# Wavelet image tokens through two attention layers, experts and a routed MLP

A Trainium2 kernel in raw Bass, and a series of changes to it. Each change is traced through the code, then its result is given.

The kernel holds 64 image pairs on 128 partitions and takes them through a wavelet tokenizer, a linear attention layer, an expert layer, a distance attention layer and a routed MLP. Each engine runs its own program, and hand-written semaphores order the engines against each other. The first attention layer has `G8` = 8 turns: gpsimd copies eight pairs of `xn` into `xs8`, the tensor engine multiplies them, and the scalar and vector engines empty PSUM and add the output into `h`. The last loop has `G4 // 2` = 8 turns with two halves `b`: gpsimd fills `xs5` and `hb`, the tensor engine carries `xs5` through the MLP, the vector engine adds `hb` into `fin`, and the sync engine sends `fin` to `out`. Each of these buffers is reused every turn, so semaphore counts computed from the turn index keep a new write behind the old reads.

## The inputs

The reference program's inputs, by name, type and shape:

~~~text
x: float32 [128, 1, 64, 64]
L0_tok_W: float32 [7, 64]
L0_tok_b: float32 [64]
L0_attn_Wk: float32 [64, 64]
L0_attn_bk: float32 [64]
L0_attn_Wq: float32 [64, 64]
L0_attn_bq: float32 [64]
L0_attn_Wv: float32 [64, 64]
L0_attn_bv: float32 [64]
L0_attn_Wr: float32 [64, 64]
L0_attn_br: float32 [64]
L0_ffn_gate_w: float32 [64, 16]
L0_ffn_gate_b: float32 [16]
L0_ffn_w1: float32 [16, 64, 128]
L0_ffn_w2: float32 [16, 64, 128]
L0_ffn_w3: float32 [16, 128, 64]
L1_attn_wqv_w: float32 [1536, 64]
L1_attn_wqv_b: float32 [1536]
L1_attn_wk: float32 [8, 64]
L1_attn_fanin_w: float32 [64, 64]
L1_attn_fanin_b: float32 [64]
L1_ffn_route_id: int32 [64]
L1_ffn_Wi: float32 [128, 64]
L1_ffn_bi: float32 [128]
L1_ffn_Wr: float32 [2, 16, 128, 128]
L1_ffn_br: float32 [2, 16, 128]
L1_ffn_Ws: float32 [2, 1, 128, 128]
L1_ffn_bs: float32 [2, 1, 128]
L1_ffn_Wo: float32 [64, 128]
L1_ffn_bo: float32 [64]
~~~

## The kernel

This version passes the check below. Parts that the changes do not touch are left out, as marked.

~~~python
from contextlib import ExitStack
import numpy as np
import concourse.bass as bass
from concourse import mybir
F32 = mybir.dt.float32
F16 = mybir.dt.float16
I32 = mybir.dt.int32
ALU = mybir.AluOpType
ACT = mybir.ActivationFunctionType
AX = mybir.AxisListType
P = 128
IMGS = 128
S = 64
D = 64
PAIRS = IMGS // 2
HEADS = 8
EXPERTS = 16
HID = 128
EPS = 1e-5
G4 = PAIRS // 4
G8 = PAIRS // 8
W_SCALE = 64.0
LO_SCALE = 2048.0
KA = 96
QK = HEADS * D
def haar_rows(n):
    lo, hi = np.zeros((n // 2, n)), np.zeros((n // 2, n))
    for k in range(n // 2):
        lo[k, 2 * k] = lo[k, 2 * k + 1] = hi[k, 2 * k] = np.sqrt(0.5)
        hi[k, 2 * k + 1] = -np.sqrt(0.5)
    return lo, hi
def resize_rows(n, to=8):
    scale = n / to
    centre = (np.arange(to) + 0.5) * scale - 0.5
    w = np.maximum(0.0, 1.0 - np.abs(centre[:, None] - np.arange(n)[None, :]) / scale)
    return w / w.sum(1, keepdims=True)
def wavelet_operators():
    l1, h1 = haar_rows(64)
    l2, h2 = haar_rows(32)
    return np.stack([resize_rows(16) @ l2 @ l1, resize_rows(16) @ h2 @ l1, resize_rows(32) @ l1, resize_rows(32) @ h1])
MAPS = [(0, 0), (1, 0), (0, 1), (1, 1), (3, 2), (2, 3), (3, 3)]
def constants():
# ... lines 43 to 67 left out
def build(nc, a, out, scratch):
    with ExitStack() as ctx:
        def sb(name, shape, dt=F32):
            return ctx.enter_context(nc.sbuf_tensor(name, shape, dt))
        def sem(name):
            return ctx.enter_context(nc.semaphore(name))
# ... lines 74 to 149 left out
        hm = big[:, 0:3072].rearrange("p (l a n) -> p l a n", l=3, a=2)
        hb = big[:, 3072:3584].rearrange("p (a n) -> p a n", a=2)
        fin = big[:, 3584:4096].rearrange("p (a n) -> p a n", a=2)
        pp = ctx.enter_context(nc.psum_tensor("pp", [P, 8, 512], F32))
        ps = [pp[:, i, :] for i in range(8)]
# ... lines 155 to 161 left out
        rowed_sb = sem("rowed_sb")
        tok_ps = sem("tok_ps")
        tok_sb = sem("tok_sb")
        tok_out = sem("tok_out")
        h_in = sem("h_in")
        ln_step = [sem(f"ln_step{k}") for k in range(4)]
        ln_sd = [sem(f"ln_sd{k}") for k in range(4)]
        xn_ready = [sem(f"xn_ready{k}") for k in range(4)]
        h_ready = [sem(f"h_ready{k}") for k in range(4)]
        x_all = big2[:, 0:PAIRS * D].rearrange("p (n j) -> p n j", j=64)
        tok_rows = big[:].rearrange("p (u n) -> p u n", u=8)
        B = {n: sem("b_" + n) for n in (
            "xs", "xs_free", "k_ps", "k_sb", "kmax", "kcen", "kexp", "ksum", "krec", "qv_ps", "qv_sb", "qmax", "qcen",
            "qexp", "qsum", "qrec", "qnorm", "kT_ps", "kT_sb", "qT_ps", "qT_sb", "ctx_ps", "ctx_sb", "att_ps", "att_sb",
            "out_ps", "out_sb")}
        moe_in = sem("moe_in")
        w12_in = sem("w12_in")
        w12_ready = sem("w12_ready")
        pads = sem("pads")
        C = {n: sem("c_" + n) for n in (
            "xs", "xT_ps", "xT_sb", "xh", "xl", "logit_ps", "logit_sb", "gate", "gap", "tanh", "disp",
            "h1_ps", "h2_ps", "silu", "hid", "y_ps", "yw", "acc", "sum")}
        l1_in = sem("l1_in")
        X = {n: sem("d_" + n) for n in (
            "xs", "xT_ps", "xT_sb", "xTq", "q_ps", "qh", "qd", "ql", "kf", "kh", "kd", "kl", "tb0", "tb1",
            "diff", "red", "exp", "attn", "z", "z1", "zr", "attk", "attq_ps", "attq", "o_ps", "sig", "den", "rden", "y",
            "yT_ps", "yT", "fan_ps", "hx", "sum", "vb_ps", "vb", "vf_ps", "vf")}
        mlp_in = sem("mlp_in")
        wc_ready = sem("wc_ready")
        M = {n: sem("e_" + n) for n in (
            "xs", "xT_ps", "xT", "h0_ps", "h0", "sel0", "sel1", "h1_ps", "h1", "h2_ps", "h2", "o_ps", "hb", "fin", "out")}
        block = ctx.enter_context(nc.Block())
        def layernorm_dve(dve, k):
            step = ln_step[k]
            total, mean, var, sd, r, t = (stat[:, n, :] for n in range(6))
            x = xn[:, 0:PAIRS, :]
            sq = big[:].rearrange("p (n d) -> p n d", d=D)
            dve.tensor_reduce(total, h[:], AX.X, ALU.add).then_inc(step, 1)
            dve.wait_ge(step, 1)
            dve.tensor_scalar(mean, total, 1.0 / D, None, ALU.mult).then_inc(step, 1)
            dve.wait_ge(step, 2)
            dve.tensor_tensor(x, h[:], mean.unsqueeze(2).to_broadcast([P, PAIRS, D]), ALU.subtract).then_inc(step, 1)
            dve.wait_ge(step, 3)
            dve.tensor_tensor(sq, x, x, ALU.mult).then_inc(step, 1)
            dve.wait_ge(step, 4)
            dve.tensor_reduce(total, sq, AX.X, ALU.add).then_inc(step, 1)
            dve.wait_ge(step, 5)
            dve.tensor_scalar(var, total, 1.0 / D, EPS, ALU.mult, ALU.add).then_inc(step, 1)
            dve.wait_ge(ln_sd[k], 1)
            dve.reciprocal(r, sd).then_inc(step, 1)
            dve.wait_ge(step, 7)
            dve.tensor_tensor(t, r, r, ALU.mult).then_inc(step, 1)
            dve.wait_ge(step, 8)
            dve.tensor_tensor(t, t, var, ALU.mult).then_inc(step, 1)
            dve.wait_ge(step, 9)
            dve.tensor_scalar(t, t, -0.5, 1.5, ALU.mult, ALU.add).then_inc(step, 1)
            dve.wait_ge(step, 10)
            dve.tensor_tensor(r, r, t, ALU.mult).then_inc(step, 1)
            dve.wait_ge(step, 11)
            dve.tensor_tensor(x, x, r.unsqueeze(2).to_broadcast([P, PAIRS, D]), ALU.mult).then_inc(xn_ready[k], 1)
        def layernorm_act(act, k):
            act.wait_ge(ln_step[k], 6)
            nc.scalar.activation(stat[:, 3, :], stat[:, 2, :], ACT.Sqrt).then_inc(ln_sd[k], 1)
        ATTN_IN = 16 * 18
        MOE_IN = 16 * 5
        L1_IN = 16 * 6
        MLP_IN = 16 * 6
        PADS = 14
        def ACC(_, g, k):
            return 15 * g + 2 * k + 1 if k >= 0 else 15 * (g - 1) + 2 * (k + 8) + 1
        w12_f = big2[:, 0:PAIRS * D].rearrange("p (w e n) -> p w e n", w=2, e=EXPERTS)
        @block.sync
        def _(sp):
# ... lines 235 to 278 left out
            def fill_blocks(made, b):
                for kind in range(2):
                    for part in range(2):
                        ready = (("qh", 1), ("ql", 1), ("kh", 1), ("kl", 1))[2 * kind + part]
                        if b == 0:
                            sp.wait_ge(X[ready[0]], made)
                        for half in range(2):
                            src = qk[64 * b + 32 * half:64 * b + 32 * half + 32, kind, part, :]
                            to = slice(64 * kind + 32 * part, 64 * kind + 32 * part + 32)
                            dst = blocks[to, b, :, half, :] if kind == 0 else blocks[to, b, half, :, :]
                            sp.dma_start(dst, src.unsqueeze(1).to_broadcast([32, 2, QK])).then_inc(X[f"tb{b}"], 16)
            def spread(p, b):
                sp.wait_ge(X["exp"], 2 * p + b + 1)
                for j in range(2):
                    for x in range(4):
                        sp.dma_start(attn[64 * b + 32 * j:64 * b + 32 * j + 32, 16 * x:16 * x + 16, :].rearrange("p s h -> p (s h)"),
                                     expd[32 * x:32 * x + 32, b, P * j:P * j + P]).then_inc(X["attn"], 16)
            def pair(made, first):
                p = made - 2
                if not first:
                    sp.wait_ge(X["diff"], 32 * p)
                    fill_blocks(None, 1)
                sp.wait_ge(X["diff"], 32 * p + 16)
                fill_blocks(made, 0)
                spread(p, 0)
                spread(p, 1)
            fill_blocks(1, 0)
            fill_blocks(1, 1)
            pair(2, True)
            with sp.Fori(3, PAIRS + 2) as made:
                pair(made, False)
            sp.wait_ge(X["attn"], 16 * 16 * PAIRS)
            sp.wait_ge(X["tb0"], 16 * 8 * (PAIRS + 1))
            with sp.Fori(0, G4 // 2) as i:
                for b in range(2):
                    sp.wait_ge(M["fin"], 2 * i + b + 1)
                    sp.dma_start(out.rearrange("(p b) s d -> (b s) p d", b=2)[:, bass.ds(8 * i + 4 * b, 4), :],
                                 fin[:, b, :].rearrange("p (n d) -> p n d", d=D)).then_inc(M["out"], 16)
            sp.wait_ge(M["out"], 16 * G4)
        @block.tensor
        def _(pe):
            pe.wait_ge(tok_in, 16 * 4)
            for o in range(2):
                for c in range(8):
                    mm = pe.matmul(ps[6 + o][:, 64 * c:64 * c + 64], c_cols[:, o, c, :], tok_w[:], start=True, stop=True)
                mm.then_inc(mapw_ps, 1)
            def rows_of(u):
                pe.wait_ge(x_in[u], 16)
                for q in range(16):
                    for high in range(2):
                        mm = pe.matmul(ps[u][64 * high:64 * high + 64, 32 * q:32 * q + 32], x_all[:, 16 * u + q, :],
                                       c_rows[:, 32 * high:32 * high + 32], start=True, stop=True)
                mm.then_inc(rowed_ps, 1)
            def columns_of(u):
                if u == 0:
                    pe.wait_ge(mapw_sb, 2)
                pe.wait_ge(rowed_sb, u // 2 + 1)
                if u >= 2:
                    pe.wait_ge(tok_sb, u - 1)
                for o in range(2):
                    mm = pe.matmul(ps[4 + u % 2], rowed[:, o, 8 * u:8 * u + 8, :].rearrange("p q r -> p (q r)"),
                                   mapw[:, o, :], start=(o == 0), stop=(o == 1))
                mm.then_inc(tok_ps, 1)
            rows_of(0)
            for u in range(4):
                if u < 3:
                    rows_of(u + 1)
                columns_of(2 * u)
                columns_of(2 * u + 1)
            pe.wait_ge(attn_in, ATTN_IN)
            with pe.Fori(0, G8) as g:
                pe.wait_ge(B["xs"], g + 1)
                pe.matmul(ps[0], wk_bd[:], xs8[:], start=True, stop=True).then_inc(B["k_ps"], 1)
                for u in range(4):
                    mm = pe.matmul(ps[1 + u // 2][:, 256 * (u % 2):256 * (u % 2) + 256], xs8[:, P * u:P * u + P],
                                   wqv_bd[:].rearrange("p a b -> p (a b)"), start=True, stop=True)
                    if u % 2:
                        mm.then_inc(B["qv_ps"], 1)
                pe.wait_ge(B["kexp"], g + 1)
                for u in range(4):
                    mm = pe.transpose(ps[3][:, P * u:P * u + P], kexp[:, 2 * u:2 * u + 2, :].rearrange("p a b -> p (a b)"),
                                      ident[:])
                mm.then_inc(B["kT_ps"], 1)
                pe.wait_ge(B["qnorm"], g + 1)
                for u in range(4):
                    mm = pe.transpose(ps[4][:, P * u:P * u + P], qv[:, u, 0, :], ident[:])
                mm.then_inc(B["qT_ps"], 1)
                pe.wait_ge(B["kT_sb"], 2 * g + 2)
                for j in range(8):
                    mm = pe.matmul(ps[5 + j // 4][:, P * (j % 4):P * (j % 4) + P], kT[:, j % 2, j // 2, :], qv[:, j // 2, 1, :],
                                   start=True, stop=True)
                    if j % 4 == 3:
                        mm.then_inc(B["ctx_ps"], 1)
                pe.wait_ge(B["qT_sb"], g + 1)
                pe.wait_ge(B["ctx_sb"], g + 1)
                for j in range(8):
                    mm = pe.matmul(ps[7][:, 64 * j:64 * j + 64], ctx_bd[:, j, :], qT[:, 64 * j:64 * j + 64],
                                   start=True, stop=True)
                mm.then_inc(B["att_ps"], 1)
                pe.wait_ge(B["att_sb"], g + 1)
                pe.matmul(ps[0], wr_bd[:], att_sb[:], start=True, stop=True).then_inc(B["out_ps"], 1)
                pe.wait_ge(B["out_sb"], g + 1)
            pe.wait_ge(moe_in, MOE_IN)
            pe.wait_ge(w12_ready, 2)
            pe.wait_ge(pads, PADS)
            def moe_turn(g):
                pe.wait_ge(C["xs"], g + 1)
                for j in range(4):
                    m = D if j else P
                    mm = pe.transpose(ps[6][0:m, P * j:P * j + P], xs4[:, D * j:D * j + m], ident[:])
                mm.then_inc(C["xT_ps"], 1)
            def moe_gate(g):
                pe.wait_ge(C["xT_sb"], g + 1)
                for j in range(4):
                    mm = pe.matmul(ps[7][:, 16 * j:16 * j + 16], xT4[:, P * j:P * j + P], gate[:], start=True, stop=True)
                mm.then_inc(C["logit_ps"], 1)
            def moe_down(g, e, first):
                k = e // 2
                pe.wait_ge(C["hid"], 16 * g + e + 1)
                if e % 2 == 0 and not (first and k < 2):
                    pe.wait_ge(C["yw"], 8 * g + k - 1)
                for j in range(4):
                    mm = pe.matmul(ps[4 + k % 2][:, 256 * (e % 2) + D * j:256 * (e % 2) + D * j + D],
                                   hid[:, e % 2, P * j:P * j + P], w3[:, e, :], start=True, stop=True)
                mm.then_inc(C["y_ps"], 1)
            def moe_group(g, b, first):
                pe.wait_ge(C["xh"], g + 1)
                pe.wait_ge(C["xl"], g + 1)
                for e in range(EXPERTS):
                    if not (first and e < 2):
                        pe.wait_ge(C["silu"], 16 * g + e - 1)
                    for n, done in enumerate(("h1_ps", "h2_ps")):
                        if n and not (first and e < 2):
                            pe.wait_ge(C["hid"], 16 * g + e - 1)
# ... lines 413 to 430 left out
            def turn(p):
                pe.wait_ge(X["xs"], p + 1)
                pe.transpose(ps[4][:, 0:P], xs1[:], ident[:]).then_inc(X["xT_ps"], 1)
            def queries(p):
                pe.wait_ge(X["xTq"], 2 * p + 2)
                pe.matmul(ps[5], xTq[:], wqv[:, 0:QK], start=True, stop=True).then_inc(X["q_ps"], 1)
            def values_b(p, b):
                pe.wait_ge(X["qd"], p + 1)
                pe.wait_ge(X["xT_sb"], p + 1)
                pe.matmul(ps[5], xT1[:, b, :], wqv[:, 2 * QK:3 * QK], start=True, stop=True).then_inc(X["vb_ps"], 1)
            def values_f(p, b, image, odd, first):
                if image == 0 and odd == 0 and not first:
                    pe.wait_ge(X["attq"], p - 1)
                w = wqv[:, QK:2 * QK].rearrange("k (n o d) -> k n o d", o=2, d=D)[:, :, odd, :]
                mm = pe.matmul(ps[6][64 * odd:64 * odd + 64, 256 * image:256 * image + 256], xT1[:, b, 64 * image:64 * image + 64],
                               w, start=True, stop=True)
                if image and odd:
                    mm.then_inc(X["vf_ps"], 1)
            def turn_attn(p):
                pe.wait_ge(X["attk"], p + 1)
                pe.wait_ge(X["vf"], p + 1)
                for n in range(4):
                    mm = pe.transpose(ps[6][:, P * n:P * n + P], attk[:, 2 * n:2 * n + 2, :].rearrange("p h s -> p (h s)"), ident[:])
                mm.then_inc(X["attq_ps"], 1)
            def attend(p, b, image):
# ... lines 456 to 463 left out
                if image == 1:
                    mm.then_inc(X["o_ps"], 1)
            def turn_y(p):
                pe.wait_ge(X["y"], p + 1)
                pe.transpose(ps[7][:, 128:128 + P], osb[:, 2:4, :].rearrange("p a d -> p (a d)"), ident[:]).then_inc(X["yT_ps"], 1)
            def fan_in(p):
                pe.wait_ge(X["yT"], p + 1)
                pe.matmul(ps[7][:, 64:128], yT[:], fan[:], start=True, stop=True).then_inc(X["fan_ps"], 1)
            def pair(p, b, first):
                for k in range(32):
                    image, blk, t = k // 16, k % 16 // 4, k % 4
                    if k % 16 == 0:
                        pe.wait_ge(X[f"tb{image}"], 16 * 8 * (p + 1))
                    if not (first and k < 2):
                        pe.wait_ge(X["red"], 32 * p + k - 1)
                    for n in range(2):
                        mm = pe.matmul(ps[2 * (k % 2) + n], pick[:, 2 * t + n, :], blocks[:, image, blk // 2, blk % 2, :],
                                       start=True, stop=True)
                    mm.then_inc(X["diff"], 1)
                    if k == 1:
                        turn(p + 1)
                    if k == 3:
                        queries(p + 1)
                    if not first:
                        if k == 7:
                            turn_attn(p - 1)
                        if k in (11, 13):
                            attend(p - 1, 1 - b, (k - 11) // 2)
                        if k == 18:
                            turn_y(p - 1)
                        if k == 21:
                            fan_in(p - 1)
                    if k == 23:
                        values_b(p + 1, 1 - b)
                    if k in (24, 25, 26, 27):
                        values_f(p + 1, 1 - b, (k - 24) // 2, k % 2, first)
            turn(0)
            queries(0)
            values_b(0, 0)
            for n in range(4):
                values_f(0, 0, n // 2, n % 2, True)
            pair(0, 0, True)
            pair(1, 1, False)
            with pe.Fori(1, PAIRS // 2) as i:
                for b in range(2):
                    pair(2 * i + b, b, False)
            turn_attn(PAIRS - 1)
            attend(PAIRS - 1, 1, 0)
            attend(PAIRS - 1, 1, 1)
            turn_y(PAIRS - 1)
            fan_in(PAIRS - 1)
            pe.wait_ge(mlp_in, MLP_IN)
            pe.wait_ge(X["sum"], PAIRS)
            pe.wait_ge(pads, PADS + 2)
            with pe.Fori(0, G4 // 2) as i:
                for b in range(2):
                    pe.wait_ge(M["xs"], 2 * i + b + 1)
                    for j in range(4):
                        m = D if j else P
                        mm = pe.transpose(ps[4 * b][0:m, P * j:P * j + P], xs5[:, b, D * j:D * j + m], ident[:])
                    mm.then_inc(M["xT_ps"], 1)
                for b in range(2):
                    pe.wait_ge(M["xT"], 2 * i + b + 1)
                    pe.matmul(ps[4 * b + 1], wi[:], xT5[:, b, :], start=True, stop=True).then_inc(M["h0_ps"], 1)
                for l in range(2):
                    for b in range(2):
                        pe.wait_ge(M[f"h{l}"], (1, 4)[l] * (2 * i + b + 1))
                        pe.wait_ge(M[f"sel{l}"], 2 * i + b + 1)
                        for j in range(4):
                            mm = pe.matmul(ps[4 * b + 2 + l][:, P * j:P * j + P], wsel[:, l, b, j, 0:HID],
                                           hm[:, l, b, P * j:P * j + P], start=True, stop=True)
                        mm.then_inc(M[f"h{l + 1}_ps"], 1)
                for b in range(2):
                    pe.wait_ge(M["h2"], 4 * (2 * i + b + 1))
                    for j in range(4):
                        mm = pe.matmul(ps[4 * b][:, D * j:D * j + D], hm[:, 2, b, P * j:P * j + P], wo[:], start=True, stop=True)
                    mm.then_inc(M["o_ps"], 1)
                pe.wait_ge(M["fin"], 2 * i + 2)
        @block.scalar
        def _(act):
            act.dma_start(c_cols[:].rearrange("p a b c -> p (a b c)"), a["c_cols"]).then_inc(tok_in, 16)
            act.dma_start(tok_w[:], a["L0_tok_W"]).then_inc(tok_in, 16)
            act.dma_start(c_rows[:], a["c_rows"]).then_inc(tok_in, 16)
            act.dma_start(tok_b[:], a["L0_tok_b"].partition_broadcast(P)).then_inc(tok_in, 16)
            for o in range(2):
                act.wait_ge(mapw_ps, o + 1)
                nc.scalar.copy(mapw[:, o, :], ps[6 + o]).then_inc(mapw_sb, 1)
            for u in range(4):
                act.wait_ge(rowed_ps, u + 1)
                nc.scalar.copy(rowed[:, :, 16 * u:16 * u + 16, :].rearrange("p o q r -> p q o r"),
                               ps[u].rearrange("p (q o r) -> p q o r", q=16, o=2)).then_inc(rowed_sb, 1)
            layernorm_act(act, 0)
            act.wait_ge(attn_in, ATTN_IN)
            with act.Fori(0, G8) as g:
                act.wait_ge(B["k_ps"], g + 1)
                nc.scalar.activation(kexp[:].rearrange("p a b -> p (a b)"), ps[0], ACT.Identity,
                                     bias=bk2[:, 0:1]).then_inc(B["k_sb"], 1)
                act.wait_ge(B["kcen"], g + 1)
                nc.scalar.activation(kexp[:], kexp[:], ACT.Exp).then_inc(B["kexp"], 1)
                act.wait_ge(B["qcen"], g + 1)
                nc.scalar.activation(qv[:, :, 0, :], qv[:, :, 0, :], ACT.Exp).then_inc(B["qexp"], 1)
                act.wait_ge(B["kT_ps"], g + 1)
                for b in range(2):
                    half = slice(64 * b, 64 * b + 64)
                    nc.scalar.copy(kT[half, b, :, :].rearrange("p a b -> p (a b)"), ps[3][half, :]).then_inc(B["kT_sb"], 1)
                act.wait_ge(B["qT_ps"], g + 1)
                nc.scalar.copy(qT[:], ps[4]).then_inc(B["qT_sb"], 1)
                act.wait_ge(B["att_ps"], g + 1)
                nc.scalar.copy(att_sb[:], ps[7]).then_inc(B["att_sb"], 1)
# ... lines 573 to 575 left out
            def moe_x(g, b):
                act.wait_ge(C["xT_ps"], g + 1)
                act.wait_ge(C["logit_ps"], g)
                nc.scalar.copy(xT4[0:D, :], ps[6][0:D, :]).then_inc(C["xT_sb"], 1)
                nc.scalar.copy(x2[0:D, b, :], ps[6][0:D, :]).then_inc(C["xh"], 1)
            def moe_group(g, b, first):
                for e in range(EXPERTS):
                    act.wait_ge(C["h1_ps"], 16 * g + e + 1)
                    if not (first and e < 2):
                        act.wait_ge(C["hid"], 16 * g + e - 1)
# ... lines 586 to 600 left out
            def prepare_x(p, b):
                act.wait_ge(X["xT_ps"], p + 1)
                nc.scalar.copy(xT1[0:D, b, :], ps[4][0:D, 0:P]).then_inc(X["xT_sb"], 1)
                act.wait_ge(X["q_ps"], p)
                for image in range(2):
                    at = slice(64 * image, 64 * image + 64)
                    nc.scalar.copy(xTq[0:D, at].rearrange("d (i x t) -> d x i t", i=2, x=4),
                                   ps[4][0:D, at].rearrange("d (x i t) -> d x i t", x=4, i=2)).then_inc(X["xTq"], 1)
            def high_q(p):
                act.wait_ge(X["q_ps"], p + 1)
                act.wait_ge(X["tb0"], 16 * 8 * p)
                act.wait_ge(X["tb1"], 16 * 8 * p)
                nc.scalar.copy(qk[:, 0, 0, :], ps[5]).then_inc(X["qh"], 1)
            def low_q(p):
                act.wait_ge(X["qd"], p + 1)
                nc.scalar.activation(qk[:, 0, 1, :], lo_f[:, 0, :], ACT.Copy, scale=LO_SCALE).then_inc(X["ql"], 1)
            def high_k(p):
                act.wait_ge(X["kf"], p + 1)
                nc.scalar.copy(qk[:, 1, 0, :], kf[:].rearrange("p h d -> p (h d)")).then_inc(X["kh"], 1)
            def low_k(p):
                act.wait_ge(X["kd"], p + 1)
                nc.scalar.activation(qk[:, 1, 1, :], lo_f[:, 1, :], ACT.Copy, scale=LO_SCALE).then_inc(X["kl"], 1)
            def exponentials(p, image, first):
                act.wait_ge(X["red"], 32 * p + 16 * image + 16)
                if not first:
                    act.wait_ge(X["attk"], p)
                    act.wait_ge(X["attn"], 16 * 16 * p)
                nc.scalar.activation(expd[:, image, :], score[:, image].rearrange("p j i t h -> p (j i t h)"), ACT.Exp,
                                     scale=-(float(D) ** -0.5)).then_inc(X["exp"], 1)
            def turned_attn(p):
                act.wait_ge(X["attq_ps"], p + 1)
                nc.scalar.copy(attq[:].rearrange("p a b -> p (a b)"), ps[6]).then_inc(X["attq"], 1)
            def gate_o(p):
                act.wait_ge(X["o_ps"], p + 1)
                nc.scalar.activation(osb[:, 0, :], ps[7][:, 0:D], ACT.Exp, scale=-1.702).then_inc(X["sig"], 1)
            def turned_y(p):
                act.wait_ge(X["yT_ps"], p + 1)
                nc.scalar.copy(yT[0:D, :], ps[7][0:D, 128:128 + P]).then_inc(X["yT"], 1)
            def values(p, b, first):
                act.wait_ge(X["vb_ps"], p + 1)
                if not first:
                    act.wait_ge(X["o_ps"], p - 1)
                nc.scalar.copy(vb[:, b].rearrange("p h d -> p (h d)"), ps[5]).then_inc(X["vb"], 1)
                act.wait_ge(X["vf_ps"], p + 1)
                nc.scalar.copy(vf[:, b].rearrange("p i n d -> p (i n d)"), ps[6]).then_inc(X["vf"], 1)
            def pair(p, b, first):
                prepare_x(p + 1, 1 - b)
                high_q(p + 1)
                high_k(p + 1)
                low_q(p + 1)
                low_k(p + 1)
                if not first:
                    turned_attn(p - 1)
                    gate_o(p - 1)
                exponentials(p, 0, first)
                if not first:
                    turned_y(p - 1)
                values(p + 1, 1 - b, first)
                exponentials(p, 1, first)
# ... lines 660 to 675 left out
            with act.Fori(0, G4 // 2) as i:
                for b in range(2):
                    act.wait_ge(M["xT_ps"], 2 * i + b + 1)
                    nc.scalar.copy(xT5[0:D, b, :], ps[4 * b][0:D, :]).then_inc(M["xT"], 1)
                for b in range(2):
                    act.wait_ge(M["h0_ps"], 2 * i + b + 1)
                    nc.scalar.activation(hm[:, 0, b, :], ps[4 * b + 1], ACT.Relu).then_inc(M["h0"], 1)
                for l in range(2):
                    for b in range(2):
# ... lines 685 to 689 left out
        def _(dve):
# ... lines 691 to 711 left out
            with dve.Fori(0, G8) as g:
# ... lines 713 to 750 left out
                dve.scalar_tensor_tensor(out=hg, in0=ps[0].rearrange("p (n d) -> p n d", d=D), scalar=br2[:, 0:1],
                                         in1=hg, op0=ALU.add, op1=ALU.add).then_inc(B["out_sb"], 1)
            dve.wait_ge(B["out_sb"], G8)
            layernorm_dve(dve, 1)
            dve.wait_ge(w12_ready, 1)
# ... lines 756 to 759 left out
            GATE = 14
            spread = [P, 4, EXPERTS]
            def low_x(g, b):
                dve.wait_ge(C["xh"], g + 1)
                dve.tensor_tensor(x2[D:P, b, :], ps[6][0:D, :], x2[0:D, b, :], ALU.subtract).then_inc(C["xl"], 1)
# ... lines 765 to 770 left out
                def after(ins):
                    n[0] += 1
                    ins.then_inc(C["gate"], 1)
                    dve.wait_ge(C["gate"], GATE * g + n[0])
                def wide(v):
                    return v.unsqueeze(2).to_broadcast(spread)
# ... lines 777 to 818 left out
            def moe_group(g, b, first):
                gates = None
                for e in range(EXPERTS):
                    dve.wait_ge(C["h2_ps"], 16 * g + e + 1)
                    dve.wait_ge(C["silu"], 16 * g + e + 1)
                    if not (first and e < 2):
# ... lines 825 to 848 left out
            def low_q(p):
                dve.wait_ge(X["qh"], p + 1)
                dve.wait_ge(X["ql"], p)
                dve.tensor_tensor(lo_f[:, 0, :], ps[5], qk[:, 0, 0, :], ALU.subtract).then_inc(X["qd"], 1)
# ... lines 853 to 860 left out
            def gate_o(p):
                dve.wait_ge(X["sig"], p + 1)
                dve.tensor_scalar(osb[:, 1, :], osb[:, 0, :], 1.0, None, ALU.add).then_inc(X["den"], 1)
                dve.wait_ge(X["den"], p + 1)
                dve.reciprocal(osb[:, 3, :], osb[:, 1, :]).then_inc(X["rden"], 1)
                dve.wait_ge(X["rden"], p + 1)
                dve.tensor_tensor(osb[:, 2, :], ps[7][:, 0:D], osb[:, 3, :], ALU.mult).then_inc(X["y"], 1)
            def finish(p, slot):
                dve.wait_ge(X["fan_ps"], p + 1)
                dve.wait_ge(X["hx"], p + 1)
                dve.tensor_tensor(h[:, slot, :], ps[7][:, 64:128], hx[:], ALU.add).then_inc(X["sum"], 1)
            def pair(p, b, slot, first):
                for k in range(32):
                    image, blk, t = k // 16, k % 16 // 4, k % 4
                    dve.wait_ge(X["diff"], 32 * p + k + 1)
                    if k % 16 == 0 and not first:
                        dve.wait_ge(X["exp"], 2 * p + image - 1)
                    dve.tensor_reduce(score[:, image, blk // 2, blk % 2, 2 * t:2 * t + 2, :].rearrange("p t h -> p (t h)"),
                                      pp[:, 2 * (k % 2):2 * (k % 2) + 2, :].rearrange("p n (h w) -> p (n h) w", w=D), AX.X, ALU.add,
                                      apply_absolute_value=True).then_inc(X["red"], 1)
                    if k == 6:
                        low_q(p + 1)
                    if not first:
                        if k == 4:
                            key_sums(p - 1)
                        if k == 16:
                            gate_o(p - 1)
                        if k == 24:
                            finish(p - 1, slot)
# ... lines 890 to 892 left out
            with dve.Fori(1, PAIRS // 2) as i:
                for b in range(2):
                    pair(2 * i + b, b, bass.ds(2 * i + b - 1, 1), False)
            key_sums(PAIRS - 1)
            gate_o(PAIRS - 1)
            finish(PAIRS - 1, slice(PAIRS - 1, PAIRS))
            dve.wait_ge(X["sum"], PAIRS)
            layernorm_dve(dve, 3)
            dve.memset(xT5[D:KA], 0.0).then_inc(pads, 1)
            dve.wait_ge(pads, PADS + 1)
            dve.memset(xT5[D:D + 1], 1.0).then_inc(pads, 1)
            dve.wait_ge(mlp_in, MLP_IN)
            for l in range(2):
                dve.tensor_tensor(ws[:, l, 0:HID], ws[:, l, 0:HID], ident[:], ALU.add).then_inc(wc_ready, 1)
            dve.wait_ge(wc_ready, 2)
            for l in range(2):
                dve.tensor_tensor(wc[:, l], wc[:, l], ws[:, l, :].unsqueeze(1).to_broadcast([P, EXPERTS, HID + 1]),
                                  ALU.add).then_inc(wc_ready, 1)
            dve.wait_ge(wc_ready, 4)
            with dve.Fori(0, G4 // 2) as i:
                for b in range(2):
                    for j in range(4):
                        r = dve.value_load(route[0:1, bass.ds(8 * i + 4 * b + j, 1)], min_val=0, max_val=EXPERTS - 1)
                        for l in range(2):
                            op = dve.tensor_copy(wsel[:, l, b, j, :].unsqueeze(1), wc[:, l, bass.ds(r, 1), :])
                            if j == 3:
                                op.then_inc(M[f"sel{l}"], 1)
                for b in range(2):
                    dve.wait_ge(M["o_ps"], 2 * i + b + 1)
                    dve.wait_ge(M["hb"], 2 * i + b + 1)
                    dve.wait_ge(M["out"], 32 * i)
                    dve.tensor_tensor(fin[:, b, :], ps[4 * b][:, 0:4 * D], hb[:, b, :], ALU.add).then_inc(M["fin"], 1)
        @block.gpsimd
        def _(pool):
            pool.wait_ge(xn_ready[0], 1)
            with pool.Fori(0, G8) as g:
                pool.wait_ge(B["out_sb"], g)
                nc.gpsimd.tensor_copy(xs8[:].rearrange("p (n d) -> p n d", d=D), xn[:, bass.ts(g, 8), :]).then_inc(B["xs"], 1)
            def load_x(g, at):
                if at is not None:
                    pool.wait_ge(C["xT_ps"], g)
                nc.gpsimd.tensor_copy(xs4[:].rearrange("p (n d) -> p n d", d=D), xn[:, at or slice(0, 4), :]).then_inc(C["xs"], 1)
            def moe_group(g, here, following):
                load_x(g + 1, following)
                for k in range(8):
                    pool.wait_ge(C["yw"], 8 * g + k + 1)
                    for n in range(2):
                        if k == 0 and n == 0:
                            pool.wait_ge(C["sum"], g)
                            nc.gpsimd.tensor_tensor(acc[:], yw[:, 0, 0, :], yw[:, 0, 1, :], ALU.add).then_inc(C["acc"], 1)
                        elif k > 0:
                            pool.wait_ge(C["acc"], 15 * g + 2 * k - 1 + n)
                            nc.gpsimd.tensor_tensor(acc[:], acc[:], yw[:, k % 2, n, :], ALU.add).then_inc(C["acc"], 1)
                pool.wait_ge(C["acc"], 15 * g + 15)
                hg = h[:, here, :]
                nc.gpsimd.tensor_tensor(hg, hg, acc[:].rearrange("p (n d) -> p n d", d=D), ALU.add).then_inc(C["sum"], 1)
            pool.wait_ge(xn_ready[1], 1)
            load_x(0, None)
            for b in range(2):
                moe_group(b, slice(4 * b, 4 * b + 4), slice(4 * b + 4, 4 * b + 8))
            with pool.Fori(1, G4 // 2) as i:
                for b in range(2):
                    moe_group(2 * i + b, bass.ds(8 * i + 4 * b, 4), bass.ds(8 * i + 4 * b + 4, 4))
            def load_pair(p, at):
                pool.wait_ge(X["xT_ps"], p)
                pool.wait_ge(X["kf"], p)
                nc.gpsimd.tensor_copy(xs1[:, 0:D].unsqueeze(1), xn[:, at, :]).then_inc(X["xs"], 1)
            def keys(p):
                pool.wait_ge(X["xs"], p + 1)
                pool.wait_ge(X["kh"], p)
                pool.wait_ge(X["kd"], p)
                nc.gpsimd.tensor_tensor(kf[:], xs1[:, 0:D].unsqueeze(1).to_broadcast([P, HEADS, D]), wk_b[:], ALU.mult).then_inc(X["kf"], 1)
            def low_k(p):
                pool.wait_ge(X["kh"], p + 1)
                pool.wait_ge(X["kl"], p)
                nc.gpsimd.tensor_tensor(lo_f[:, 1, :], kf[:].rearrange("p h d -> p (h d)"), qk[:, 1, 0, :],
                                        ALU.subtract).then_inc(X["kd"], 1)
            def normalise(p):
                pool.wait_ge(X["zr"], p + 1)
                pool.wait_ge(X["o_ps"], p)
                nc.gpsimd.tensor_tensor(attk[:].rearrange("p h s -> p s h"), attn[:],
                                        zst[:, 2, :].unsqueeze(1).to_broadcast([P, S, HEADS]), ALU.mult).then_inc(X["attk"], 1)
            def residual(p, at):
                pool.wait_ge(X["sum"], p)
                nc.gpsimd.tensor_tensor(hx[:].unsqueeze(1), h[:, at, :], xn[:, at, :], ALU.add).then_inc(X["hx"], 1)
            def pair(p, last, following, first):
                load_pair(p + 1, following)
                keys(p + 1)
                low_k(p + 1)
                if not first:
                    normalise(p - 1)
                    residual(p - 1, last)
            pool.wait_ge(xn_ready[2], 1)
            pool.wait_ge(pads, PADS)
            pool.wait_ge(l1_in, L1_IN)
            load_pair(0, slice(0, 1))
            keys(0)
            low_k(0)
            pair(0, None, slice(1, 2), True)
            pair(1, slice(0, 1), slice(2, 3), False)
            with pool.Fori(1, PAIRS // 2) as i:
                for b in range(2):
                    pair(2 * i + b, bass.ds(2 * i + b - 1, 1), bass.ds(2 * i + b + 1, 1), False)
            normalise(PAIRS - 1)
            residual(PAIRS - 1, slice(PAIRS - 1, PAIRS))
            pool.wait_ge(xn_ready[3], 1)
            pool.wait_ge(mlp_in, MLP_IN)
            with pool.Fori(0, G4 // 2) as i:
                for b in range(2):
                    pool.wait_ge(M["xT_ps"], 2 * i)
                    nc.gpsimd.tensor_copy(xs5[:, b, :].rearrange("p (n d) -> p n d", d=D),
                                          xn[:, bass.ds(8 * i + 4 * b, 4), :]).then_inc(M["xs"], 1)
                for b in range(2):
                    pool.wait_ge(M["fin"], 2 * i)
                    nc.gpsimd.tensor_tensor(hb[:, b, :].rearrange("p (n d) -> p n d", d=D), h[:, bass.ds(8 * i + 4 * b, 4), :],
                                            bo[:].unsqueeze(1).to_broadcast([P, 4, D]), ALU.add).then_inc(M["hb"], 1)
def kernel(**inputs):
    import concourse.bacc as bacc
    from concourse.bass_utils import run_bass_kernel_spmd
    f = {n: np.ascontiguousarray(v) for n, v in inputs.items()}
    x = f.pop("x").reshape(PAIRS, 2, 64, 64).transpose(1, 2, 0, 3).reshape(P, PAIRS, 64)
    f["x_rows"] = np.ascontiguousarray(x)
    for new, old in (("wk0_t", "L0_attn_Wk"), ("wq0_t", "L0_attn_Wq"), ("wv0_t", "L0_attn_Wv"), ("wr0_t", "L0_attn_Wr")):
        f[new] = np.ascontiguousarray(f.pop(old).T)
    f["wqv_t"] = np.ascontiguousarray(f.pop("L1_attn_wqv_w").T)
    f["fanin_t"] = np.ascontiguousarray(f.pop("L1_attn_fanin_w").T)
    f["wi_t"] = np.ascontiguousarray(f.pop("L1_ffn_Wi").T)
    f["wo_t"] = np.ascontiguousarray(f.pop("L1_ffn_Wo").T)
    f["wrb_t"] = np.concatenate([f.pop("L1_ffn_Wr").transpose(3, 0, 1, 2), f.pop("L1_ffn_br").transpose(2, 0, 1)[..., None]], 3)
    f["wsb_t"] = np.concatenate([f.pop("L1_ffn_Ws")[:, 0].transpose(2, 0, 1), f.pop("L1_ffn_bs")[:, 0].T[..., None]], 2)
    f.update(constants())
    nc = bacc.Bacc("TRN2", target_bir_lowering=False, num_devices=1)
    a = {n: nc.dram_tensor("in_" + n, v.shape, mybir.dt.from_np(v.dtype), kind="ExternalInput").ap() for n, v in f.items()}
    out = nc.dram_tensor("out", (IMGS, S, D), F32, kind="ExternalOutput").ap()
    scratch = nc.dram_tensor("token_rows", (IMGS * S, D), F32, kind="Internal").ap()
    build(nc, a, out, scratch)
    r = run_bass_kernel_spmd(nc, [{"in_" + n: v for n, v in f.items()}], core_ids=[0])
    return r.results[0]["out"]
~~~

## The check

Each version is built for the chip and then run in the instruction-level simulator with its race detector on. The run must end, and the outputs must be finite and agree with the reference within bounds. A version can fail by a data race (a PSUM bank conflict among them), a semaphore race, a deadlock, NaN or inf, wrong values, a read of memory that it has not written, or a refusal by the build. The simulator fills memory that was never written with NaN and refuses most reads of bytes that still belong to an earlier tile.

## Change 1, to the kernel above

~~~diff
--- before.py
+++ after.py
@@ -189,7 +189,7 @@
         mlp_in = sem("mlp_in")
         wc_ready = sem("wc_ready")
         M = {n: sem("e_" + n) for n in (
-            "xs", "xT_ps", "xT", "h0_ps", "h0", "sel0", "sel1", "h1_ps", "h1", "h2_ps", "h2", "o_ps", "hb", "fin", "out")}
+            "xs", "xT_ps", "xT", "h0_ps", "h0", "sel0", "sel1", "h1_ps", "h1", "h2_ps", "h2", "o_ps", "hb", "fin", "out", "free", "sent")}
         block = ctx.enter_context(nc.Block())
         def layernorm_dve(dve, k):
             step = ln_step[k]
@@ -309,11 +309,14 @@
                 pair(made, False)
             sp.wait_ge(X["attn"], 16 * 16 * PAIRS)
             sp.wait_ge(X["tb0"], 16 * 8 * (PAIRS + 1))
+            sp.sem_inc(M["sent"], 1)
             with sp.Fori(0, G4 // 2) as i:
                 for b in range(2):
                     sp.wait_ge(M["fin"], 2 * i + b + 1)
                     sp.dma_start(out.rearrange("(p b) s d -> (b s) p d", b=2)[:, bass.ds(8 * i + 4 * b, 4), :],
                                  fin[:, b, :].rearrange("p (n d) -> p n d", d=D)).then_inc(M["out"], 16)
+                sp.wait_ge(M["out"], 32 * i + 32)
+                sp.sem_inc(M["sent"], 1)
             sp.wait_ge(M["out"], 16 * G4)
         @block.tensor
         def _(pe):
@@ -346,6 +349,7 @@
                 columns_of(2 * u)
                 columns_of(2 * u + 1)
             pe.wait_ge(attn_in, ATTN_IN)
+            pe.sem_inc(B["xs_free"], 1)
             with pe.Fori(0, G8) as g:
                 pe.wait_ge(B["xs"], g + 1)
                 pe.matmul(ps[0], wk_bd[:], xs8[:], start=True, stop=True).then_inc(B["k_ps"], 1)
@@ -378,6 +382,7 @@
                 pe.wait_ge(B["att_sb"], g + 1)
                 pe.matmul(ps[0], wr_bd[:], att_sb[:], start=True, stop=True).then_inc(B["out_ps"], 1)
                 pe.wait_ge(B["out_sb"], g + 1)
+                pe.sem_inc(B["xs_free"], 1)
             pe.wait_ge(moe_in, MOE_IN)
             pe.wait_ge(w12_ready, 2)
             pe.wait_ge(pads, PADS)
@@ -515,6 +520,7 @@
             pe.wait_ge(mlp_in, MLP_IN)
             pe.wait_ge(X["sum"], PAIRS)
             pe.wait_ge(pads, PADS + 2)
+            pe.sem_inc(M["free"], 1)
             with pe.Fori(0, G4 // 2) as i:
                 for b in range(2):
                     pe.wait_ge(M["xs"], 2 * i + b + 1)
@@ -539,6 +545,7 @@
                         mm = pe.matmul(ps[4 * b][:, D * j:D * j + D], hm[:, 2, b, P * j:P * j + P], wo[:], start=True, stop=True)
                     mm.then_inc(M["o_ps"], 1)
                 pe.wait_ge(M["fin"], 2 * i + 2)
+                pe.sem_inc(M["free"], 1)
         @block.scalar
         def _(act):
             act.dma_start(c_cols[:].rearrange("p a b c -> p (a b c)"), a["c_cols"]).then_inc(tok_in, 16)
@@ -920,7 +927,7 @@
                 for b in range(2):
                     dve.wait_ge(M["o_ps"], 2 * i + b + 1)
                     dve.wait_ge(M["hb"], 2 * i + b + 1)
-                    dve.wait_ge(M["out"], 32 * i)
+                    dve.wait_ge(M["sent"], i + 1)
                     dve.tensor_tensor(fin[:, b, :], ps[4 * b][:, 0:4 * D], hb[:, b, :], ALU.add).then_inc(M["fin"], 1)
         @block.gpsimd
         def _(pool):
@@ -999,11 +1006,10 @@
             pool.wait_ge(mlp_in, MLP_IN)
             with pool.Fori(0, G4 // 2) as i:
                 for b in range(2):
-                    pool.wait_ge(M["xT_ps"], 2 * i)
+                    pool.wait_ge(M["free"], i + 1)
                     nc.gpsimd.tensor_copy(xs5[:, b, :].rearrange("p (n d) -> p n d", d=D),
                                           xn[:, bass.ds(8 * i + 4 * b, 4), :]).then_inc(M["xs"], 1)
                 for b in range(2):
-                    pool.wait_ge(M["fin"], 2 * i)
                     nc.gpsimd.tensor_tensor(hb[:, b, :].rearrange("p (n d) -> p n d", d=D), h[:, bass.ds(8 * i + 4 * b, 4), :],
                                             bo[:].unsqueeze(1).to_broadcast([P, 4, D]), ALU.add).then_inc(M["hb"], 1)
 def kernel(**inputs):
~~~

The change adds `M["free"]` and `M["sent"]`, lets the sync and tensor engines raise them and `B["xs_free"]`, and makes the last loop's vector and gpsimd waits use the first two, dropping gpsimd's wait on `M["fin"]`. Two things are to be checked: whether `M["free"]` at `i + 1` covers the previous turn's reads of `xs5` and `hb`, and whether `M["sent"]` at `i + 1` covers its transfers from `fin`.

`M["free"]` gets one count before the tensor engine's loop and one at the end of each turn, after `pe.wait_ge(M["fin"], 2 * i + 2)`. Count `i + 1` therefore means that `M["fin"]` reached 2i in turn `i - 1`. The vector additions that read `hb[:, b, :]` carry `M["fin"]`, so both halves of `hb` have been read. Each addition waits for `M["o_ps"]`, which sits on a matmul issued after the transposes of `xs5`. The Trainium skill's TensorE page states that matmuls complete in program order, so those reads are over too. gpsimd's `hb` writes stand behind the same `M["free"]` wait, and turn 0 needs only the count raised before the loop.

`M["sent"]` gets one count before the sync engine's loop, ahead of its first `M["fin"]` wait, and one after each `sp.wait_ge(M["out"], 32 * i + 32)`. Count `i + 1` means `M["out"]` reached 32i when exactly 2i transfers of 16 had been issued, so each has landed. The new vector and gpsimd waits ask for nothing from their own turn, and the sync engine's new wait asks only for transfers it has already issued, so no circle forms. The `B["xs_free"]` increments hold nothing back.

Verdict: it passes the check.

Result: the version passed the check.

## Change 2, on top of change 1

~~~diff
--- before.py
+++ after.py
@@ -933,7 +933,7 @@
         def _(pool):
             pool.wait_ge(xn_ready[0], 1)
             with pool.Fori(0, G8) as g:
-                pool.wait_ge(B["out_sb"], g)
+                pool.wait_ge(B["xs_free"], g + 1)
                 nc.gpsimd.tensor_copy(xs8[:].rearrange("p (n d) -> p n d", d=D), xn[:, bass.ts(g, 8), :]).then_inc(B["xs"], 1)
             def load_x(g, at):
                 if at is not None:
~~~

The gpsimd loop that fills `xs8` now waits for `B["xs_free"]` at `g + 1`, which the tensor engine raises before its loop and after each turn, in place of `B["out_sb"]` at `g`. Two things are to be checked: whether `B["xs_free"]` reaches `g + 1` without needing turn `g`'s `B["xs"]`, and whether that count follows every read of `xs8` in turn `g - 1`.

The tensor engine runs `pe.sem_inc(B["xs_free"], 1)` after `pe.wait_ge(attn_in, ATTN_IN)` and before its loop, where `B["xs"]` is first awaited. That supplies count 1 for gpsimd's turn 0. For turn `g`, the remaining `g` counts come from the ends of turns 0 to `g - 1`, and turn `g - 1` needs `B["xs"]` at `g`, which copy `g - 1` has already raised. The eight waits ask for 1 to 8 while 1 + 8 increments stand in the program, and no wait depends on its own copy.

In turn `g - 1` the readers of `xs8` are the `ps[0]` key matmul and the four `wqv_bd` matmuls. The `att_ps` increment sits on a later matmul, and the Trainium skill's TensorE page says that matmuls complete in program order. The scalar engine raises `B["att_sb"]` after waiting for `att_ps`, and the tensor engine waits for it before reaching its end-of-turn increment. That increment also stands behind `pe.wait_ge(B["out_sb"], g + 1)`; in turn `g - 1` this is the count `g` that gpsimd awaited in the version it starts from. The copy therefore follows every read.

Verdict: it passes the check.

Result: the version passed the check.

## Change 3, on top of change 2

~~~diff
--- before.py
+++ after.py
@@ -349,7 +349,6 @@
                 columns_of(2 * u)
                 columns_of(2 * u + 1)
             pe.wait_ge(attn_in, ATTN_IN)
-            pe.sem_inc(B["xs_free"], 1)
             with pe.Fori(0, G8) as g:
                 pe.wait_ge(B["xs"], g + 1)
                 pe.matmul(ps[0], wk_bd[:], xs8[:], start=True, stop=True).then_inc(B["k_ps"], 1)
~~~

The tensor engine's increment of `B["xs_free"]` before its `G8` loop is removed, which leaves the one at the end of each turn. Two things are to be checked: whether gpsimd's wait for `B["xs_free"]` at `g + 1` can be met before the tensor engine needs `B["xs"]` at `g + 1`, and whether the remaining increments supply as many counts as gpsimd's `G8` waits require.

In turn 0 gpsimd runs `pool.wait_ge(B["xs_free"], g + 1)`, which asks for 1, and only then issues the `xs8` copy whose `.then_inc(B["xs"], 1)` raises `B["xs"]` to 1. The tensor engine's turn 0 begins with `pe.wait_ge(B["xs"], g + 1)`, which also asks for 1. Its `pe.sem_inc(B["xs_free"], 1)` is now the last line of that turn, behind every matmul and behind `pe.wait_ge(B["out_sb"], g + 1)`. So gpsimd waits with `B["xs_free"]` at 0 for the end of a tensor turn that cannot start, and the tensor engine waits with `B["xs"]` at 0 for the copy behind gpsimd's wait. The circle closes in turn 0.

In total, `G8` = 8 end-of-turn increments match gpsimd's eight waits for 1 to 8. Each count would arrive one turn late, since count `g + 1` is raised at the end of turn `g` and gpsimd needs it before turn `g` begins.

The other engines stop behind this pair: the first key matmul never raises `B["k_ps"]`, so the scalar engine's wait for it at 1 holds and `B["k_sb"]` stays at 0.

Verdict: it deadlocks.

Result: the version deadlocked.

~~~text
DeadlockException: Deadlock detected!
simulate(): machine quiescent with 49 timeline(s) still parked — deadlock:
  core 0 I-113: parked on SemWait { wait: SyncWait { sync_type: semaphore, id: 160, ant_name: Some("w12_ready"), wait_mode: sem_ge_imm, wait_value: Some(2), wait_reg: None }, receive_overhead_ns: 0 }
  core 0 I-2260: parked on SemWait { wait: SyncWait { sync_type: semaphore, id: 133, ant_name: Some("b_k_ps"), wait_mode: sem_ge_reg, wait_value: None, wait_reg: Some("Activation_tmp_2257") }, receive_overhead_ns: 8 }
  core 0 I-2262: parked on DeviceAcquire { device: Engine { engine: Activation, component: WAIT_STAGE }, role: OTHER, parts: DeviceParts { mask: 65535, mode: 0 } }
[cut]
~~~

## Change 4, on top of change 1

~~~diff
--- before.py
+++ after.py
@@ -927,7 +927,7 @@
                 for b in range(2):
                     dve.wait_ge(M["o_ps"], 2 * i + b + 1)
                     dve.wait_ge(M["hb"], 2 * i + b + 1)
-                    dve.wait_ge(M["sent"], i + 1)
+                    dve.wait_ge(M["out"], 32 * i)
                     dve.tensor_tensor(fin[:, b, :], ps[4 * b][:, 0:4 * D], hb[:, b, :], ALU.add).then_inc(M["fin"], 1)
         @block.gpsimd
         def _(pool):
~~~

Before writing `fin`, the vector engine again waits for `M["out"]` at `32 * i` in place of `M["sent"]` at `i + 1`, while the sync engine still raises `M["sent"]`. Two things are to be checked: whether `M["out"]` can reach `32 * i` only once both earlier transfers from `fin` have landed, and whether the sync engine's wait for `M["out"]` at `32 * i + 32` can always be met.

Each sync transfer from `fin` adds 16 to `M["out"]` and is issued only after `sp.wait_ge(M["fin"], 2 * i + b + 1)`. When the vector engine stands before its `b` = 0 write of turn `i`, it has raised `M["fin"]` at most 2i times, so at most 2i transfers have been issued and `M["out"]` can be at most 32i. Reaching `32 * i` therefore needs the full 16 from every one of them, and the Trainium skill's DMA page states that only the full 16 means that all data landed. The `b` = 1 write stands later in the same vector program, behind that same count, so a transfer of the current turn cannot stand in for an old one.

The sync engine awaits `32 * i + 32` after issuing 2(i + 1) transfers, and these bring exactly that count by themselves. The last of them needs `M["fin"]` at 2i + 2, from a vector write whose own wait for `M["out"]` asks only for 32i, a count that the earlier turns' transfers supply. In turn 0 that is 0. No wait leads back to itself, and the sync engine's `M["sent"]` increments hold nothing back.

Verdict: it passes the check.

Result: the version passed the check.
